# Splitting the GNN neighbour gather into bf16 parts: staged adjacency counts, three-part feature rows, a degree-selected matmul path

A Trainium2 kernel in raw Bass, reviewed for correctness before it was run.

## The reference

~~~python
import numpy as np
import jax
import jax.numpy as jnp
def _softmax(x, axis=-1):
    return jax.nn.softmax(x, axis=axis)
def _gelu(x):
    return jax.nn.gelu(x, approximate=True)
def _silu(x):
    return jax.nn.silu(x)
def _sigmoid(x):
    return jax.nn.sigmoid(x)
def _layernorm(x, axis=-1, eps=1e-05):
    m = jnp.mean(x, axis=axis, keepdims=True)
    v = jnp.var(x, axis=axis, keepdims=True)
    return (x - m) / jnp.sqrt(v + eps)
def _scatter_add(tgt, idx, src, axis=0):
    return tgt.at[idx].add(src)
def _segment_sum(src, seg, n):
    return jax.ops.segment_sum(src, seg, n)
kernel_name = 'mk_gnn_ffn_d1_gnn_r8_aaa181'
def setup_inputs(seed: int=0):
    np.random.seed(seed)
    _w = jnp.asarray
    def _rec_inputs():
        import jax
        import jax.numpy as jnp
        _gk = jax.random.key(seed)
        x = -6.415e-05 + 1 * jax.random.normal(jax.random.fold_in(_gk, 1), (1250, 512), jnp.float32)
        src = jax.random.randint(jax.random.fold_in(_gk, 2), (20000,), 0, 1250, jnp.int32)
        dst = jnp.minimum((1250 * jax.random.uniform(jax.random.fold_in(_gk, 3), (20000,)) ** 2.0).astype(jnp.int32), 9999)
        _o = jnp.argsort(dst, stable=True)
        src = src[_o]
        dst = dst[_o]
        return (x, src, dst)
    x, src, dst = _rec_inputs()
    def _L0_gnn_setup():
        import jax, jax.numpy as jnp
        import numpy as np
        N, E, D_IN, D_H = (2500, 40000, 512, 512)
        ALPHA = 0.1
        LAMBDA = 1.0
        def _gcn2_layer(h, h0, src, dst, norm, w1, w2, b, layer):
            beta = float(np.log(LAMBDA / layer + 1.0))
            x = h * norm
            agg = jax.ops.segment_sum(x[src], dst, num_segments=h.shape[0])
            agg = agg * norm
            f = agg * (1.0 - ALPHA)
            f0 = h0 * ALPHA
            rst = (1.0 - beta) * f + beta * (f @ w1) + (1.0 - beta) * f0 + beta * (f0 @ w2) + b
            return jax.nn.relu(rst)
        key = jax.random.key(seed)
        ks = jax.random.split(key, 12)
        feat = jax.random.normal(ks[0], (N, D_IN), dtype=jnp.float32)
        src = jax.random.randint(ks[1], (E,), 0, N, dtype=jnp.int32)
        dst = jax.random.randint(ks[2], (E,), 0, N, dtype=jnp.int32)
        s = 0.05
        fc_w = jax.random.normal(ks[3], (D_H, D_IN), dtype=jnp.float32) * s
        fc_b = jax.random.normal(ks[4], (D_H,), dtype=jnp.float32) * s
        w1_1 = jax.random.normal(ks[5], (D_H, D_H), dtype=jnp.float32) * s
        w2_1 = jax.random.normal(ks[6], (D_H, D_H), dtype=jnp.float32) * s
        b_1 = jax.random.normal(ks[7], (D_H,), dtype=jnp.float32) * s
        w1_2 = jax.random.normal(ks[8], (D_H, D_H), dtype=jnp.float32) * s
        w2_2 = jax.random.normal(ks[9], (D_H, D_H), dtype=jnp.float32) * s
        b_2 = jax.random.normal(ks[10], (D_H,), dtype=jnp.float32) * s
        return {'feat': feat, 'src': src, 'dst': dst, 'fc_w': fc_w, 'fc_b': fc_b, 'w1_1': w1_1, 'w2_1': w2_1, 'b_1': b_1, 'w1_2': w1_2, 'w2_2': w2_2, 'b_2': b_2}
    _L0_gnn_all = _L0_gnn_setup()
    _L0_gnn_in = {k: v for k, v in _L0_gnn_all.items() if k in ('fc_w', 'fc_b', 'w1_1', 'w2_1', 'b_1', 'w1_2', 'w2_2', 'b_2')}
    del _L0_gnn_all
    def _L0_ffn_setup():
        import jax, jax.numpy as jnp
        import numpy as np
        INPUT_SIZE = 512
        HIDDEN_SIZE = 512
        key = jax.random.key(seed)
        ks = jax.random.split(key, 9)
        B, T, I, H = (64, 512, INPUT_SIZE, HIDDEN_SIZE)
        scale = 1.0 / np.sqrt(I + H)
        x = jax.random.normal(ks[0], (B, T, I), dtype=jnp.float32)
        def lin(kw, kb):
            W = jax.random.uniform(kw, (I + H, H), minval=-scale, maxval=scale, dtype=jnp.float32)
            b = jax.random.uniform(kb, (H,), minval=-scale, maxval=scale, dtype=jnp.float32)
            return (W, b)
        W_f, b_f = lin(ks[1], ks[2])
        W_i, b_i = lin(ks[3], ks[4])
        W_c, b_c = lin(ks[5], ks[6])
        W_o, b_o = lin(ks[7], ks[8])
        return {'x': x, 'W_f': W_f, 'b_f': b_f, 'W_i': W_i, 'b_i': b_i, 'W_c': W_c, 'b_c': b_c, 'W_o': W_o, 'b_o': b_o}
    _L0_ffn_all = _L0_ffn_setup()
    _L0_ffn_in = {k: v for k, v in _L0_ffn_all.items() if k in ('W_f', 'b_f', 'W_i', 'b_i', 'W_c', 'b_c', 'W_o', 'b_o')}
    del _L0_ffn_all
    return {'x': x, 'src': src, 'dst': dst, 'L0_gnn_fc_w': _L0_gnn_in['fc_w'], 'L0_gnn_fc_b': _L0_gnn_in['fc_b'], 'L0_gnn_w1_1': _L0_gnn_in['w1_1'], 'L0_gnn_w2_1': _L0_gnn_in['w2_1'], 'L0_gnn_b_1': _L0_gnn_in['b_1'], 'L0_gnn_w1_2': _L0_gnn_in['w1_2'], 'L0_gnn_w2_2': _L0_gnn_in['w2_2'], 'L0_gnn_b_2': _L0_gnn_in['b_2'], 'L0_ffn_W_f': _L0_ffn_in['W_f'], 'L0_ffn_b_f': _L0_ffn_in['b_f'], 'L0_ffn_W_i': _L0_ffn_in['W_i'], 'L0_ffn_b_i': _L0_ffn_in['b_i'], 'L0_ffn_W_c': _L0_ffn_in['W_c'], 'L0_ffn_b_c': _L0_ffn_in['b_c'], 'L0_ffn_W_o': _L0_ffn_in['W_o'], 'L0_ffn_b_o': _L0_ffn_in['b_o']}
def reference(x, src, dst, L0_gnn_fc_w, L0_gnn_fc_b, L0_gnn_w1_1, L0_gnn_w2_1, L0_gnn_b_1, L0_gnn_w1_2, L0_gnn_w2_2, L0_gnn_b_2, L0_ffn_W_f, L0_ffn_b_f, L0_ffn_W_i, L0_ffn_b_i, L0_ffn_W_c, L0_ffn_b_c, L0_ffn_W_o, L0_ffn_b_o):
    import jax
    import jax.numpy as jnp
    def _L0_gnn_ref(feat, src, dst, fc_w, fc_b, w1_1, w2_1, b_1, w1_2, w2_2, b_2):
        import jax, jax.numpy as jnp
        import numpy as np
        N, E, D_IN, D_H = (2500, 40000, 512, 512)
        ALPHA = 0.1
        LAMBDA = 1.0
        def _gcn2_layer(h, h0, src, dst, norm, w1, w2, b, layer):
            beta = float(np.log(LAMBDA / layer + 1.0))
            x = h * norm
            agg = jax.ops.segment_sum(x[src], dst, num_segments=h.shape[0])
            agg = agg * norm
            f = agg * (1.0 - ALPHA)
            f0 = h0 * ALPHA
            rst = (1.0 - beta) * f + beta * (f @ w1) + (1.0 - beta) * f0 + beta * (f0 @ w2) + b
            return jax.nn.relu(rst)
        n = feat.shape[0]
        h = feat @ fc_w.T + fc_b
        deg = jax.ops.segment_sum(jnp.ones_like(dst, dtype=h.dtype), dst, num_segments=n)
        norm = jnp.clip(deg, 1.0, None) ** (-0.5)
        norm = norm[:, None]
        res = _gcn2_layer(h, h, src, dst, norm, w1_1, w2_1, b_1, layer=1)
        out = _gcn2_layer(res, h, src, dst, norm, w1_2, w2_2, b_2, layer=2)
        return out
    def _L0_ffn_ref(x, W_f, b_f, W_i, b_i, W_c, b_c, W_o, b_o):
        import jax, jax.numpy as jnp
        import numpy as np
        INPUT_SIZE = 512
        HIDDEN_SIZE = 512
        B, T, I = x.shape
        H = W_f.shape[1]
        h0 = jnp.zeros((B, H), dtype=x.dtype)
        c0 = jnp.zeros((B, H), dtype=x.dtype)
        def step(carry, x_t):
            h_prev, c_prev = carry
            combined = jnp.concatenate((x_t, h_prev), axis=1)
            f_t = jax.nn.sigmoid(combined @ W_f + b_f)
            i_t = jax.nn.sigmoid(combined @ W_i + b_i)
            c_tilde = jnp.tanh(combined @ W_c + b_c)
            c_t = f_t * c_prev + i_t * c_tilde
            o_t = jax.nn.sigmoid(combined @ W_o + b_o)
            h_t = o_t * jnp.tanh(c_t)
            return ((h_t, c_t), h_t)
        _, hs = jax.lax.scan(step, (h0, c0), jnp.swapaxes(x, 0, 1))
        return jnp.swapaxes(hs, 0, 1)
    x = x + _L0_gnn_ref(_layernorm(x, axis=-1), src, dst, L0_gnn_fc_w, L0_gnn_fc_b, L0_gnn_w1_1, L0_gnn_w2_1, L0_gnn_b_1, L0_gnn_w1_2, L0_gnn_w2_2, L0_gnn_b_2)
    x = x + _L0_ffn_ref(_layernorm(x, axis=-1)[None], L0_ffn_W_f, L0_ffn_b_f, L0_ffn_W_i, L0_ffn_b_i, L0_ffn_W_c, L0_ffn_b_c, L0_ffn_W_o, L0_ffn_b_o)[0]
    return x
_drawn_inputs = setup_inputs
def setup_inputs(seed=0):
    import zlib
    import numpy as np
    out = dict(_drawn_inputs(seed))
    spreads = {}
    factors = {'L0_gnn_fc_b': 3.595,
     'L0_gnn_w2_1': 5.481,
     'L0_gnn_b_1': 3.331,
     'L0_ffn_W_f': 4.816,
     'L0_ffn_b_f': 64.0,
     'L0_ffn_W_i': 2.897,
     'L0_ffn_b_i': 64.0,
     'L0_ffn_b_c': 7.274,
     'L0_ffn_W_o': 2.81,
     'L0_ffn_b_o': 61.563}
    for name, (base, spread) in spreads.items():
        noise = np.random.default_rng([zlib.crc32(name.encode()), seed]).standard_normal(out[name].shape)
        drawn = base * np.exp(spread * noise) if base else spread * noise
        out[name] = jnp.asarray(drawn.astype(out[name].dtype))
    for name, factor in factors.items():
        out[name] = (out[name] * factor).astype(out[name].dtype)
    return out
~~~

## The kernel before

This version passed the check below.

Parts that the change does not touch are left out, as marked.

~~~python
from contextlib import ExitStack
import math
import concourse.bass as bass
from concourse import mybir
F32 = mybir.dt.float32
BF16 = mybir.dt.bfloat16
I32 = mybir.dt.int32
I16 = mybir.dt.int16
ALU = mybir.AluOpType
ACT = mybir.ActivationFunctionType
AX = mybir.AxisListType
P = 128
BANKS = 8
BANK = 512
ALPHA = 0.1
LAMBDA = 1.0
EPS = 1e-5
def gnn_lstm_kernel(nc, x, src, dst, fc_w, fc_b, w1_1, w2_1, b_1, w1_2, w2_2, b_2,
                    W_f, b_f, W_i, b_i, W_c, b_c, W_o, b_o, out):
    N, D = x.shape
    E = src.shape[0]
    K = D // P
    R = 125
    T = N // R
    EP = E // (2 * R)
    G = 4 * K
    NBLK = [(a, min(BANK, N - a)) for a in range(0, N, BANK)]
    B = len(NBLK)
    PER = BANK // R
    CB = -(-T // PER)
    DEG_AT = (T - PER * (CB - 1)) * R
    HOT = T * R + P - R + 3
    assert T * R == N and EP * 2 * R == E and T % 2 == 0 and EP <= P and 2 * CB < BANKS
    with ExitStack() as ctx:
        def sb(name, shape, dt=F32):
            return ctx.enter_context(nc.sbuf_tensor(name, shape, dt))
        def sem(name):
            return ctx.enter_context(nc.semaphore(name))
        X_AT = 0
        ROWS_AT = X_AT + T * D
        GW_AT = ROWS_AT + T * D
        GNN_W_AT = GW_AT + 2 * K * D
        A_AT = GNN_W_AT + 4 * K * D
        COL_AT = A_AT + T * N
        NORM_AT = COL_AT + 3 * K * N
        SPLIT_AT = ROWS_AT + G * N
        WX_AT = SPLIT_AT + 3 * D
        XT_AT = WX_AT + G * D
        W_AT = XT_AT + K * N
        HALF = K * G * P // 2
        W_END = W_AT + 3 * HALF
        END = max(W_END, NORM_AT + N)
        arena_at = -(-nc.sbuf_base // 32) * 32
        arena = sb("arena", [P, END])
        def region(at, n, parts=P):
            return arena[0:parts, at:at + n]
        xr = region(X_AT, T * D, R).rearrange("p (t d) -> p t d", t=T)
        rows = region(ROWS_AT, T * D, R).rearrange("p (t d) -> p t d", t=T)
        fcw, fct = [region(GW_AT + n * K * D, K * D).rearrange("p (k d) -> p k d", k=K) for n in range(2)]
        w11, w21, w12, w22 = [region(GNN_W_AT + n * K * D, K * D).rearrange("p (k d) -> p k d", k=K)
                              for n in range(4)]
        adj = region(A_AT, T * N, R).rearrange("p (t n) -> p t n", t=T)
        colA, h0T, aggT = [region(COL_AT + n * K * N, K * N).rearrange("p (k n) -> p k n", k=K)
                           for n in range(3)]
        at = [COL_AT]
        def early(n, parts):
            at[0] += n
            assert at[0] <= NORM_AT
            return region(at[0] - n, n, parts)
        edge_i = [early(2 * R, EP).bitcast(I32) for s in range(2)]
        edge_f = [early(2 * R, EP) for s in range(2)]
        edge_c = early(4 * EP, R).rearrange("p (s h e) -> p s h e", s=2, h=2)
        iota = early(HOT // 2, R).bitcast(I16)
        hot_src = [early(HOT // 2, R).bitcast(BF16) for h in range(4)]
        hot_dst = [early((R + 1) // 2, R).bitcast(BF16)[:, 0:R] for h in range(4)]
        zeros = early(BANK // 2, R).bitcast(BF16)
        ones = early(P // 2, R).bitcast(BF16)
        block_at = early(T, EP)
        pair_up = early(1, EP)
        pair_down = early(1, EP)
        reach = early(2, EP)
        meets = early(2 * T, EP).rearrange("p (s t) -> p s t", s=2)
        keys = early(2 * T, EP).rearrange("p (s t) -> p s t", s=2)
        ends = early(2 * T, EP).rearrange("p (s t) -> p s t", s=2)
        span = early(3 * T, 1).rearrange("p (s t) -> p s t", s=3)
        span_up = early(T, 1)
        halves = early(T, 1).bitcast(I32)
        spans = early(3 * T, 1).bitcast(I32).rearrange("p (s t) -> p s t", s=3)
# ... lines 89 to 93 left out
        SLOTS = 3
        split = [region(SPLIT_AT + n * D, D) for n in range(SLOTS)]
        WIN = 418
        WINS = [(a, min(WIN, N - a) if a == 0 else 416) for a in (0, 418, 834)]
        assert sum(w for _, w in WINS) == N
        Q = len(WINS)
        U = Q * K
        OPN = K * (N + 2) // 2
        LIVE = 3
# ... lines 103 to 107 left out
        gate = [region(gates_at + n * 4 * WIN, 4 * WIN).rearrange("p (g n) -> p g n", g=4) for n in range(LIVE)]
        cells = region(cells_at, K * WIN).rearrange("p (k n) -> p k n", k=K)
        hT = region(W_AT + HALF, K * N).rearrange("p (k n) -> p k n", k=K)
        assert W_AT + HALF + K * N <= W_END - OPN
        z4 = zT.rearrange("p (g k) n -> p g k n", g=4)
        wh = region(SPLIT_AT, G * D).rearrange("p (k g d) -> p k g d", k=K, g=4)
        norm_b = region(NORM_AT, N)
        zx_kept = nc.dram_tensor("zx_kept", [P, G * N], F32).ap()
        ident = sb("ident", [P, P])
        ones_f = sb("ones_f", [1, T])
        sums = sb("sums", [P, 2, T])
        minus_mean = sb("minus_mean", [P, T])
        norm_c = sb("norm_c", [P, T])
        bias_r = sb("bias_r", [3 * K + G, P])
        bias = sb("bias", [P, 3 * K + G])
        stats = sb("stats", [P, T, 6])
        mv = sb("mv", [P, T, 2])
        rstd = sb("rstd", [P, T])
        cell = sb("cell", [P, K])
        h_now = sb("h_now", [P, K])
        z_now = sb("z_now", [P, G])
        gates = sb("gates", [P, G])
        ig = sb("ig", [P, K])
        fc = sb("fc", [P, K])
        tc = sb("tc", [P, K])
# ... lines 133 to 136 left out
        ps = ctx.enter_context(nc.psum_tensor("ps", [P, BANKS, BANK], F32))
# ... lines 138 to 146 left out
        edges_turned = sem("edges_turned")
        edges_ready = sem("edges_ready")
        keys_ready = sem("keys_ready")
        ends_ready = sem("ends_ready")
        spans_ready = sem("spans_ready")
        zeros_ready = sem("zeros_ready")
        hot_ready = sem("hot_ready")
        sums_ready = sem("sums_ready")
        means_ready = sem("means_ready")
        squares_ready = sem("squares_ready")
        scale_ready = sem("scale_ready")
        degrees_ready = sem("degrees_ready")
        hot_used = sem("hot_used")
        counted = sem("counted")
        block_out = sem("block_out")
        filled = [sem(f"filled{b}") for b in range(BANKS)]
        emptied = [sem(f"emptied{b}") for b in range(BANKS)]
        chained = sem("chained")
        stat_ready = sem("stat_ready")
        var_ready = sem("var_ready")
        std_ready = sem("std_ready")
        root_ready = sem("root_ready")
        norm_ready = sem("norm_ready")
        cell_step = sem("cell_step")
        hT_ready = sem("hT_ready")
# ... lines 172 to 205 left out
        for name, c in counts.items():
            first[name] = at
            at += c
        def bank(stage, i):
            return ps[:, (first[stage] + i) % BANKS, :]
        def wait_filled(eng, stage, i):
# ... lines 212 to 224 left out
        REST_LIMIT = 2.0 ** -5
        CHANGE_LIMIT = 2.0 ** -15
# ... lines 227 to 233 left out
        A, D_, E_ = 0, 2, 3
# ... lines 235 to 251 left out
        def _(sp):
# ... lines 253 to 261 left out
            for i in range(K * B - BANKS, K * B):
                wait_emptied(sp, "agg2", i)
            for g, w in enumerate((W_f, W_i, W_o, W_c)):
                sp.dma_start(wx[:, :, g, :], w[0:D, :].rearrange("(k p) d -> p k d", p=P)).then_inc(wx_in, 16)
# ... lines 266 to 273 left out
            for i in range(G * B - BANKS, G * B):
                wait_emptied(sp, "z", i)
            sp.dma_start(zx_kept, region(ROWS_AT, G * N)).then_inc(zx_saved, 16)
            sp.wait_ge(zx_saved, 16)
            sp.wait_ge(flag_ready, 1)
            with sp.If(sp.value_load(flag[0:1, 0:1], min_val=0, max_val=1) != 0):
                sp.dma_start(region(ROWS_AT, G * N), zx_kept).then_inc(zx_back, 16)
                for g, w in enumerate((W_f, W_i, W_o, W_c)):
                    sp.dma_start(wh[:, :, g, :], w[D:2 * D, :].rearrange("(k p) d -> p k d", p=P)).then_inc(wh_in, 16)
# ... lines 283 to 288 left out
        def _(pool):
            nc.gpsimd.memset(ident[:, :], 0.0).then_inc(consts, 1)
            nc.gpsimd.iota(iota, [[1, HOT]], base=0, channel_multiplier=0).then_inc(consts, 1)
            for to, pattern, base, step in ((block_at, [[R, T]], 0, 0), (pair_up, [[0, 1]], 1, 1),
                                            (pair_down, [[0, 1]], EP, -1)):
                nc.gpsimd.iota(to, pattern, base=base, channel_multiplier=step,
                               allow_small_or_imprecise_dtypes=True).then_inc(consts, 1)
            nc.gpsimd.memset(ones_f[:, :], 1.0).then_inc(consts, 1)
            nc.gpsimd.memset(ones, 1.0).then_inc(consts, 1)
            pool.wait_ge(consts, 7)
            nc.gpsimd.affine_select(out=ident[:, :], in_=ident[:, :], compare_op=ALU.not_equal, fill=1.0,
                                    base=0, pattern=[[-1, P]], channel_multiplier=1).then_inc(consts, 1)
            pool.wait_ge(keys_ready, 2)
            nc.gpsimd.partition_all_reduce(ends[:, :, :], keys[:, :, :], EP, bass.bass_isa.ReduceOp.max)\
                .then_inc(ends_ready, 1)
            pool.wait_ge(sums_ready, T)
            nc.gpsimd.tensor_scalar(minus_mean[0:R, :], sums[0:R, 0, :], -1.0 / D, 0.0, ALU.mult, ALU.add)\
                .then_inc(means_ready, 1)
            pool.wait_ge(squares_ready, T)
            nc.gpsimd.tensor_scalar(rstd[0:R, :], sums[0:R, 1, :], 1.0 / D, EPS, ALU.mult, ALU.add)\
                .then_inc(var_ready, 1)
            def sweep(s, sw):
                for i in range(U + 1):
                    if i < U:
                        g = gate[i % LIVE][:, :, 0:WINS[i // K][1]]
                        pool.wait_ge(unit_gated, s * (2 * U) + (2 * i + 2))
                        nc.gpsimd.tensor_tensor(g[:, 1, :], g[:, 1, :], g[:, 3, :], ALU.mult).then_inc(ig_ready, 1)
                    if i >= 1:
                        a, w = WINS[(i - 1) // K]
                        j = (i - 1) % K
                        g = gate[(i - 1) % LIVE][:, :, 0:w]
                        pool.wait_ge(tanh_ready, s * U + i)
                        if sw.to is None:
                            nc.gpsimd.tensor_tensor(hT[:, j, a:a + w], g[:, 2, :], g[:, 3, :], ALU.mult)\
                                .then_inc(state_out, 1)
                            pool.wait_ge(state_out, i)
                            nc.gpsimd.tensor_tensor(g[:, 2, :], hT[:, j, a:a + w], oper[A][:, j, 1 + a:1 + a + w],
                                                    ALU.subtract).then_inc(hidden_ready, 1)
                            continue
                        if sw.taken:
                            h, done = g[:, 2, :], hidden_ready
                        else:
                            h, done = oper[sw.to][:, j, 1 + a:1 + a + w], oper_ready
                        nc.gpsimd.tensor_tensor(h, g[:, 2, :], g[:, 3, :], ALU.mult).then_inc(done, 1)
            pool.wait_ge(started, 3)
            all_sweeps(pool, sweep)
        @block.tensor
        def _(pe):
            pe.wait_ge(consts, 8)
            pe.wait_ge(edges_f, 2)
            for s in range(2):
                for h in range(2):
                    mm = nc.tensor.transpose(ps[0:R, BANKS - 1, (2 * s + h) * EP:(2 * s + h + 1) * EP],
                                             edge_f[s][:, h * R:(h + 1) * R], ident[0:EP, 0:EP])
            mm.then_inc(edges_turned, 1)
            pe.wait_ge(zeros_ready, 1)
            pe.wait_ge(spans_ready, 1)
            with pe.Fori(0, T // 2) as np_:
                for half in range(2):
                    n = np_ * 2 + half
                    count = pe.value_load(spans[0:1, 1, bass.ds(n, 1)], min_val=1, max_val=EP // 2)
                    base = pe.value_load(spans[0:1, 2, bass.ds(n, 1)], min_val=0, max_val=T * EP)
                    pe.wait_ge(block_out, n + 1)
                    for b in range(CB):
                        nc.tensor.matmul(ps[:, CB * half + b, 0:DEG_AT + R if b == CB - 1 else PER * R],
# ... lines 354 to 356 left out
                    with pe.Fori(0, count) as i:
                        for k in range(4):
# ... lines 359 to 361 left out
                            for m in range(T):
                                mm = nc.tensor.matmul(ps[:, CB * half + m // PER, m % PER * R:(m % PER + 1) * R],
                                                      hot_src[k][:, m * R:m * R + P], hot_dst[k],
                                                      start=False, stop=False, skip_group_check=True)
                            mm.then_inc(hot_used, 1)
                    nc.tensor.matmul(ps[:, CB * half, 0:1], zeros[:, 0:P], zeros[:, 0:1],
                                     start=False, stop=True, skip_group_check=True).then_inc(counted, 1)
            pe.wait_ge(block_out, T + 2)
            pe.wait_ge(bias_in, 16 * 7)
            fill(nc.tensor.transpose(bank("bias", 0)[:, 0:3 * K + G], bias_r[:, :], ident[0:3 * K + G, 0:3 * K + G]),
# ... lines 372 to 392 left out
                                                 cols[:, k, t * R:(t + 1) * R], ident[:, :])
                    fill(mm, stage, t)
            def dense(stage, pairs):
                for f in range(K):
                    for n, (a, w) in enumerate(NBLK):
                        wait_bank(pe, stage, f * B + n)
                        for j, (wt, cols) in enumerate(pairs):
                            for k in range(K):
                                mm = nc.tensor.matmul(bank(stage, f * B + n)[:, 0:w], wt[:, k, f * P:(f + 1) * P],
                                                      cols[:, k, a:a + w], start=(j + k == 0),
                                                      stop=(j == len(pairs) - 1 and k == K - 1))
                        fill(mm, stage, f * B + n)
            def gather(stage, before):
                for i in range(T):
                    wait_emptied(pe, before, i)
                for f in range(K):
                    for n, (a, w) in enumerate(NBLK):
                        wait_bank(pe, stage, f * B + n)
                        for s in range(T):
                            mm = nc.tensor.matmul(bank(stage, f * B + n)[:, 0:w], rows[:, s, f * P:(f + 1) * P],
                                                  adj[:, s, a:a + w], start=(s == 0), stop=(s == T - 1))
                        fill(mm, stage, f * B + n)
            pe.wait_ge(ln_rows, T)
            to_columns("xT")
            wait_bank(pe, "norm", 0)
            pe.wait_ge(norm_ready, 1)
            for t in range(T):
                mm = nc.tensor.transpose(bank("norm", 0)[0:R, t:t + 1], norm_b[0:1, t * R:(t + 1) * R],
                                         ident[0:1, 0:1])
            fill(mm, "norm", 0)
            for t in range(T):
                wait_emptied(pe, "xT", t)
            dense("h0", [(fct, colA)])
            to_rows("h0r", h0T, [("h0", i) for i in range(K * B)])
            gather("agg1", "h0r")
            pe.wait_ge(folded, 4 * (1 + K))
            for i in range(K * B):
                wait_emptied(pe, "agg1", i)
            dense("res1", [(w11, aggT), (w21, h0T)])
            to_rows("res1r", colA, [("res1", i) for i in range(K * B)])
            gather("agg2", "res1r")
            for i in range(K * B):
                wait_emptied(pe, "agg2", i)
            dense("res2", [(w12, aggT), (w22, h0T)])
            to_rows("res2r", colA, [("res2", i) for i in range(K * B)])
            pe.wait_ge(ln_rows, 2 * T)
            to_columns("x2T")
            pe.wait_ge(wx_in, 16 * 4)
            for t in range(T):
                wait_emptied(pe, "x2T", t)
            for g in range(G):
                for n, (a, w) in enumerate(NBLK):
                    wait_bank(pe, "z", g * B + n)
# ... lines 446 to 450 left out
            def sweep(s, sw):
                for i in range(U if sw.parts else 0):
# ... lines 453 to 457 left out
                    for q in range(4):
                        for n, part in enumerate(sw.parts):
                            for k in range(K):
                                mm = nc.tensor.matmul(ps[:, 4 * (j % 2) + q, 0:w],
                                                      w_part[part][:, k, q, j * P:(j + 1) * P],
                                                      oper[sw.source][:, k, a:a + w], start=(n + k == 0),
                                                      stop=(n == len(sw.parts) - 1 and k == K - 1))
                    mm.then_inc(unit_summed, 1)
            pe.wait_ge(low_ready, 4 * K)
            pe.wait_ge(started, 3)
# ... lines 468 to 470 left out
            pe.wait_ge(worst_ready, 1)
            nc.tensor.transpose(ps[0:1, 0, 0:P], worst[:, 0:1], ident[:, :]).then_inc(worst_turned, 1)
            pe.wait_ge(flag_ready, 1)
            with pe.If(pe.value_load(flag[0:1, 0:1], min_val=0, max_val=1) != 0):
                pe.wait_ge(wh_in, 16 * 4)
                with pe.Fori(0, N) as t:
                    pe.wait_ge(h_ready, t + 2)
                    for g in range(G):
                        for k in range(K):
                            mm = nc.tensor.matmul(ps[:, 0, g:g + 1], wh[:, k, g // K, (g % K) * P:(g % K + 1) * P],
                                                  h_now[:, k:k + 1], start=(k == 0), stop=(k == K - 1))
                    mm.then_inc(gates_ready, 1)
                pe.wait_ge(hT_ready, N)
            to_rows("out", hT, [])
        @block.scalar
        def _(act):
            def roots(n):
                act.wait_ge(var_ready, n)
                nc.scalar.activation(rstd[0:R, :], rstd[0:R, :], ACT.Sqrt).then_inc(std_ready, 1)
            def columns_out(stage, to, func, b):
                for f in range(K):
                    for n, (a, w) in enumerate(NBLK):
                        wait_filled(act, stage, f * B + n)
                        empty(nc.scalar.activation(to[:, f, a:a + w], bank(stage, f * B + n)[:, 0:w], func,
                                                   bias=bias[:, b + f:b + f + 1]), stage, f * B + n)
            act.wait_ge(x_in, 16)
            for t in range(T):
                nc.scalar.activation(rows[:, t, :], xr[:, t, :], ACT.Identity, accum_out=sums[0:R, 0, t:t + 1])\
                    .then_inc(sums_ready, 1)
            act.wait_ge(means_ready, 1)
            act.wait_ge(sums_ready, T)
            for t in range(T):
                nc.scalar.activation(rows[:, t, :], xr[:, t, :], ACT.Square, bias=minus_mean[0:R, t:t + 1],
                                     accum_out=sums[0:R, 1, t:t + 1]).then_inc(squares_ready, 1)
            roots(1)
            with act.Fori(0, T // 2) as np_:
                for half in range(2):
                    n = np_ * 2 + half
                    act.wait_ge(counted, n + 1)
                    for b in range(CB):
                        k = min(PER, T - b * PER)
                        nc.scalar.copy(adj[:, b * PER:b * PER + k, bass.ds(n * R, R)],
                                       ps[0:R, CB * half + b, 0:k * R].rearrange("p (m d) -> p m d", m=k))
                    nc.scalar.copy(norm_b[:, bass.ds(n * R, R)],
                                   ps[:, CB * half + CB - 1, DEG_AT:DEG_AT + R]).then_inc(block_out, 1)
            act.wait_ge(scale_ready, 2)
            for t in range(T):
                nc.scalar.activation(rows[:, t, :], xr[:, t, :], ACT.Identity, bias=minus_mean[0:R, t:t + 1],
                                     scale=rstd[0:R, t:t + 1]).then_inc(ln_rows, 1)
            act.wait_ge(degrees_ready, 1)
            nc.scalar.activation(norm_b, norm_b, ACT.Sqrt).then_inc(root_ready, 1)
            wait_emptied(act, "bias", 0)
            columns_out("h0", h0T, ACT.Identity, 0)
            columns_out("res1", colA, ACT.Relu, K)
            columns_out("res2", colA, ACT.Relu, 2 * K)
            roots(2)
            for t in range(T):
                wait_filled(act, "x2T", t)
                empty(nc.scalar.copy(xT[:, :, t * R:(t + 1) * R],
                                     bank("x2T", t)[:, 0:K * R].rearrange("p (k r) -> p k r", k=K)), "x2T", t)
            m = 0
            for g in range(0, G, 2):
                for n, (a, w) in enumerate(NBLK):
                    wait_filled(act, "z", g * B + n)
                    empty(nc.scalar.activation(zT[:, g, a:a + w], bank("z", g * B + n)[:, 0:w], ACT.Identity,
                                               bias=bias[:, 3 * K + g:3 * K + g + 1]), "z", g * B + n)
                    if m < 4 * K:
                        act.wait_ge(piece_in[m % SLOTS], 16 * (m // SLOTS + 1))
                        nc.scalar.copy(w_part[0][:, m // 4, m % 4, :], split[m % SLOTS]).then_inc(high_ready, 1)
                    if 1 <= m <= 4 * K:
                        act.wait_ge(rest_ready, m)
                        nc.scalar.copy(w_part[1][:, (m - 1) // 4, (m - 1) % 4, :], split[(m - 1) % SLOTS])\
                            .then_inc(mid_ready, 1)
                    m += 1
            def squared(l):
                g = gate[l % LIVE][:, :, 0:WINS[l // K][1]]
                act.wait_ge(rest_taken, l + 1)
                nc.scalar.activation(g[:, 3, :], g[:, 2, :], ACT.Square, accum_out=change[:, 0, l:l + 1])
                nc.scalar.activation(g[:, 1, :], g[:, 0, :], ACT.Square, accum_out=change[:, 1, l:l + 1])\
                    .then_inc(oper_ready, 1)
            def sweep(s, sw):
                for i in range(U + 1):
                    if i < U:
                        a, w = WINS[i // K]
                        g = gate[i % LIVE][:, :, 0:w]
                        if sw.parts:
                            act.wait_ge(z_added, s * U + (i + 3 - U))
                        elif i >= LIVE:
                            act.wait_ge(oper_ready, i - LIVE + 1)
                        if sw.keep:
                            act.wait_ge(oper_ready, s * U + (i - LIVE + 1))
                        z = g if sw.parts and not sw.keep else z4[:, :, i % K, a:a + w]
                        nc.scalar.activation(g[:, 0:3, :], z[:, 0:3, :], ACT.Sigmoid).then_inc(unit_gated, 1)
                        nc.scalar.activation(g[:, 3, :], z[:, 3, :], ACT.Tanh).then_inc(unit_gated, 1)
                    if i >= 1:
                        w = WINS[(i - 1) // K][1]
                        act.wait_ge(cells_ready, s * U + i)
                        nc.scalar.activation(gate[(i - 1) % LIVE][:, 3, 0:w], cells[:, (i - 1) % K, 0:w],
                                             ACT.Tanh).then_inc(tanh_ready, 1)
                    if i >= 2 and sw.to is None:
                        squared(i - 2)
                if sw.to is None:
                    squared(U - 1)
            act.wait_ge(started, 3)
            for i in range(G * B - BANKS, G * B):
                wait_emptied(act, "z", i)
            all_sweeps(act, sweep)
            act.wait_ge(flag_ready, 1)
            with act.If(act.value_load(flag[0:1, 0:1], min_val=0, max_val=1) != 0):
                with act.Fori(0, N) as t:
                    act.wait_ge(z_ready, t + 1)
                    nc.scalar.activation(gates[:, 0:3 * K], z_now[:, 0:3 * K], ACT.Sigmoid).then_inc(act_ready, 1)
                    nc.scalar.activation(gates[:, 3 * K:G], z_now[:, 3 * K:G], ACT.Tanh).then_inc(act_ready, 1)
                    act.wait_ge(c_ready, t + 1)
                    nc.scalar.activation(tc[:, :], cell[:, :], ACT.Tanh).then_inc(tc_ready, 1)
        @block.vector
        def _(dve):
            link_n = [0]
            def link(ins):
                link_n[0] += 1
                ins.then_inc(chained, 1)
                dve.wait_ge(chained, link_n[0])
            def normalize(n):
                for t in range(T):
                    nc.vector.bn_stats(stats[0:R, t, :], xr[:, t, :]).then_inc(stat_ready, 1)
                dve.wait_ge(stat_ready, T)
                for t in range(T):
                    ins = nc.vector.bn_aggr(mv[0:R, t, :], stats[0:R, t, :])
                link(ins)
                nc.vector.tensor_scalar(rstd[0:R, :], mv[0:R, :, 1], EPS, None, ALU.add).then_inc(var_ready, 1)
                dve.wait_ge(std_ready, n)
                link(nc.vector.reciprocal(rstd[0:R, :], rstd[0:R, :]))
                for t in range(T):
                    nc.vector.tensor_scalar(rows[:, t, :], xr[:, t, :], mv[0:R, t, 0:1], rstd[0:R, t:t + 1],
                                            ALU.subtract, ALU.mult).then_inc(ln_rows, 1)
            def rows_out(stage):
                for t in range(T):
                    wait_filled(dve, stage, t)
                    empty(nc.vector.tensor_scalar(rows[:, t, :], bank(stage, t)[0:R, :], norm_c[0:R, t:t + 1],
                                                  None, ALU.mult), stage, t)
            def sums_out(stage):
                for f in range(K):
                    for n, (a, w) in enumerate(NBLK):
                        wait_filled(dve, stage, f * B + n)
                        empty(nc.vector.scalar_tensor_tensor(
                            out=aggT[:, f, a:a + w], in0=bank(stage, f * B + n)[:, 0:w], scalar=1.0 - ALPHA,
                            in1=norm_b[:, a:a + w], op0=ALU.mult, op1=ALU.mult), stage, f * B + n)
            dve.wait_ge(edges_in, 32)
            for s in range(2):
                nc.vector.tensor_copy(edge_f[s], edge_i[s]).then_inc(edges_f, 1)
            nc.vector.memset(zeros[:, :], 0.0).then_inc(zeros_ready, 1)
            for n in range(2):
                nc.vector.memset(change[:, n, :], 0.0).then_inc(block_out, 1)
            for n in range(4):
                nc.vector.memset(hot_src[n], 0.0).then_inc(hot_used, 1)
# ... lines 626 to 631 left out
            link(nc.vector.tensor_tensor(meets[:, 0, :], meets[:, 0, :], meets[:, 1, :], ALU.mult))
            nc.vector.tensor_scalar(keys[:, 0, :], meets[:, 0, :], pair_up, None, ALU.mult).then_inc(keys_ready, 1)
            nc.vector.tensor_scalar(keys[:, 1, :], meets[:, 0, :], pair_down, None, ALU.mult).then_inc(keys_ready, 1)
            dve.wait_ge(edges_turned, 1)
            nc.vector.tensor_copy(edge_c.rearrange("p s h e -> p (s h e)"),
                                  ps[0:R, BANKS - 1, 0:4 * EP]).then_inc(edges_ready, 1)
            dve.wait_ge(ends_ready, 1)
            link(nc.vector.tensor_scalar(ends[0:1, 0, :], ends[0:1, 0, :], 1.0, None, ALU.max))
# ... lines 640 to 661 left out
                        e = nc.s_assert_within(first_pair + i * 2 + k // 2, 0, EP - 1,
                                               skip_runtime_bounds_check_because="a span ends at the last pair")
                        nc.vector.tensor_scalar(hot_dst[k], iota[:, bass.ds(n * R, R)],
                                                edge_c[:, 1, k % 2, bass.ds(e, 1)], None, ALU.is_equal)
                        nc.vector.tensor_scalar(hot_src[k], iota, edge_c[:, 0, k % 2, bass.ds(e, 1)], None,
                                                ALU.is_equal).then_inc(hot_ready, 1)
            dve.wait_ge(std_ready, 1)
            nc.vector.reciprocal(rstd[0:R, :], rstd[0:R, :]).then_inc(scale_ready, 1)
            dve.wait_ge(scale_ready, 1)
            nc.vector.tensor_tensor(minus_mean[0:R, :], minus_mean[0:R, :], rstd[0:R, :], ALU.mult)\
                .then_inc(scale_ready, 1)
            dve.wait_ge(block_out, T + 2)
            nc.vector.tensor_scalar(norm_b, norm_b, 1.0, None, ALU.max).then_inc(degrees_ready, 1)
            wait_filled(dve, "bias", 0)
            empty(nc.vector.tensor_copy(bias[:, :], bank("bias", 0)[:, 0:3 * K + G]), "bias", 0)
            for o in range(K):
                wait_filled(dve, "fct", o)
                empty(nc.vector.tensor_copy(fct[:, :, o * P:(o + 1) * P],
                                            bank("fct", o).rearrange("p (k d) -> p k d", k=K)), "fct", o)
            dve.wait_ge(root_ready, 1)
            nc.vector.reciprocal(norm_b, norm_b).then_inc(norm_ready, 1)
            for t in range(T):
                wait_filled(dve, "xT", t)
                empty(nc.vector.tensor_copy(colA[:, :, t * R:(t + 1) * R],
                                            bank("xT", t)[:, 0:K * R].rearrange("p (k r) -> p k r", k=K)), "xT", t)
            wait_filled(dve, "norm", 0)
            ins = nc.vector.tensor_copy(norm_c[0:R, :], bank("norm", 0)[0:R, 0:T])
            empty(ins, "norm", 0)
            wait_emptied(dve, "norm", 0)
            dve.wait_ge(w_in, 16 * 5)
            n = 0
            for layer, pair in ((1, (w11, w21)), (2, (w12, w22))):
                beta = math.log(LAMBDA / layer + 1.0)
                for w, c in zip(pair, (1.0, ALPHA)):
                    nc.vector.tensor_scalar(w, w, c * beta, None, ALU.mult).then_inc(folded, 1)
                    n += 1
                    dve.wait_ge(folded, n)
                    for k in range(K):
                        d = w[:, k, k * P:(k + 1) * P]
                        nc.vector.scalar_tensor_tensor(out=d, in0=ident[:, :], scalar=c * (1.0 - beta), in1=d,
                                                       op0=ALU.mult, op1=ALU.add).then_inc(folded, 1)
                        n += 1
            dve.wait_ge(norm_ready, 1)
            rows_out("h0r")
            sums_out("agg1")
            rows_out("res1r")
            sums_out("agg2")
            for t in range(T):
                wait_filled(dve, "res2r", t)
                empty(nc.vector.tensor_tensor(xr[:, t, :], xr[:, t, :], bank("res2r", t)[0:R, :], ALU.add),
                      "res2r", t)
            for t in range(T):
                wait_emptied(dve, "res2r", t)
            normalize(2)
            m = 0
            for g in range(1, G, 2):
                for n, (a, w) in enumerate(NBLK):
                    wait_filled(dve, "z", g * B + n)
# ... lines 720 to 722 left out
                    if m < 4 * K:
                        dve.wait_ge(high_ready, m + 1)
                        nc.vector.tensor_tensor(split[m % SLOTS], split[m % SLOTS],
                                                w_part[0][:, m // 4, m % 4, :], ALU.subtract).then_inc(rest_ready, 1)
                    if 1 <= m <= 4 * K:
                        l = m - 1
                        dve.wait_ge(mid_ready, m)
                        nc.vector.tensor_tensor(w_part[2][:, l // 4, l % 4, :], split[l % SLOTS],
                                                w_part[1][:, l // 4, l % 4, :], ALU.subtract).then_inc(low_ready, 1)
                    m += 1
            for i in range(G * B - BANKS, G * B):
# ... lines 734 to 740 left out
            def sweep(s, sw):
                for i in range(U + 2):
                    if i < U and sw.parts:
# ... lines 744 to 748 left out
                        nc.vector.tensor_tensor(z if sw.keep else gate[i % LIVE][:, :, 0:w], z,
                                                ps[:, half:half + 4, 0:w], ALU.add).then_inc(z_added, 1)
                    if 1 <= i <= U:
                        l = i - 1
# ... lines 753 to 759 left out
                        nc.vector.tensor_tensor_scan(cells[:, j, 0:w], g[:, 0, :], g[:, 1, :],
                                                     0.0 if l < K else cells[:, j, last - 1:last],
                                                     ALU.mult, ALU.add).then_inc(cells_ready, 1)
                    if i >= 2 and sw.taken:
                        l = i - 2
# ... lines 765 to 826 left out
_INS = ["x", "src", "dst", "L0_gnn_fc_w", "L0_gnn_fc_b", "L0_gnn_w1_1", "L0_gnn_w2_1", "L0_gnn_b_1",
        "L0_gnn_w1_2", "L0_gnn_w2_2", "L0_gnn_b_2", "L0_ffn_W_f", "L0_ffn_b_f", "L0_ffn_W_i", "L0_ffn_b_i",
        "L0_ffn_W_c", "L0_ffn_b_c", "L0_ffn_W_o", "L0_ffn_b_o"]
def kernel(**inputs):
# ... lines 831 to 836 left out
    for name in _INS:
        a = np.ascontiguousarray(inputs[name])
        arrays[f"in_{name}"] = a
        args.append(nc.dram_tensor(f"in_{name}", a.shape, mb.dt.from_np(a.dtype), kind="ExternalInput").ap())
    out = nc.dram_tensor("out_0", inputs["x"].shape, mb.dt.float32, kind="ExternalOutput").ap()
# ... lines 842 to 844 left out
~~~

## The change

The change replaces the fp32 matmuls of the neighbour gather with bf16 matmuls that keep fp32-like accuracy. Each normalised feature row is split into three bf16 parts, shared out over ScalarE, VectorE and GpSimd. The adjacency counts are staged in fp32, and GpSimd splits them into a high and a low bf16 part. When no degree exceeds 256 the high count part is exact, so three products suffice; otherwise a runtime flag selects all six.

~~~diff
--- before.py
+++ after.py
@@ -58,9 +58,13 @@
         rows = region(ROWS_AT, T * D, R).rearrange("p (t d) -> p t d", t=T)
         fcw, fct = [region(GW_AT + n * K * D, K * D).rearrange("p (k d) -> p k d", k=K) for n in range(2)]
         w11, w21, w12, w22 = [region(GNN_W_AT + n * K * D, K * D).rearrange("p (k d) -> p k d", k=K)
                               for n in range(4)]
-        adj = region(A_AT, T * N, R).rearrange("p (t n) -> p t n", t=T)
+        adj = [region(A_AT + n * T * N // 2, T * N // 2, R).bitcast(BF16).rearrange("p (t n) -> p t n", t=T)
+               for n in range(2)]
+        row_part = [region(ROWS_AT + n * T * D // 2, T * D // 2, R).bitcast(BF16)
+                    .rearrange("p (t d) -> p t d", t=T) for n in range(3)]
+        left = [region(ROWS_AT + 3 * T * D // 2 + n * D, D, R) for n in range(2)]
         colA, h0T, aggT = [region(COL_AT + n * K * N, K * N).rearrange("p (k n) -> p k n", k=K)
                            for n in range(3)]
         at = [COL_AT]
         def early(n, parts):
@@ -72,8 +76,9 @@
         edge_c = early(4 * EP, R).rearrange("p (s h e) -> p s h e", s=2, h=2)
         iota = early(HOT // 2, R).bitcast(I16)
         hot_src = [early(HOT // 2, R).bitcast(BF16) for h in range(4)]
         hot_dst = [early((R + 1) // 2, R).bitcast(BF16)[:, 0:R] for h in range(4)]
+        block_counts = [early(N, R) for h in range(2)]
         zeros = early(BANK // 2, R).bitcast(BF16)
         ones = early(P // 2, R).bitcast(BF16)
         block_at = early(T, EP)
         pair_up = early(1, EP)
@@ -116,8 +121,10 @@
         ident = sb("ident", [P, P])
         ones_f = sb("ones_f", [1, T])
         sums = sb("sums", [P, 2, T])
         minus_mean = sb("minus_mean", [P, T])
+        many = sb("many", [P, 1])
+        many_flag = sb("many_flag", [1, 1], I32)
         norm_c = sb("norm_c", [P, T])
         bias_r = sb("bias_r", [3 * K + G, P])
         bias = sb("bias", [P, 3 * K + G])
         stats = sb("stats", [P, T, 6])
@@ -155,8 +162,14 @@
         means_ready = sem("means_ready")
         squares_ready = sem("squares_ready")
         scale_ready = sem("scale_ready")
         degrees_ready = sem("degrees_ready")
+        many_ready = sem("many_ready")
+        counts_high = sem("counts_high")
+        counts_split = sem("counts_split")
+        part1_ready = sem("part1_ready")
+        part2_ready = sem("part2_ready")
+        part3_ready = sem("part3_ready")
         hot_used = sem("hot_used")
         counted = sem("counted")
         block_out = sem("block_out")
         filled = [sem(f"filled{b}") for b in range(BANKS)]
@@ -306,8 +319,23 @@
                 .then_inc(means_ready, 1)
             pool.wait_ge(squares_ready, T)
             nc.gpsimd.tensor_scalar(rstd[0:R, :], sums[0:R, 1, :], 1.0 / D, EPS, ALU.mult, ALU.add)\
                 .then_inc(var_ready, 1)
+            for half in range(2):
+                nc.gpsimd.memset(block_counts[half], 0.0).then_inc(counts_split, 1)
+            with pool.Fori(0, T // 2) as np_:
+                for half in range(2):
+                    n = np_ * 2 + half
+                    pool.wait_ge(block_out, n + 3)
+                    block_ = block_counts[half].rearrange("p (m d) -> p m d", m=T)
+                    high, low = [a[:, :, bass.ds(n * R, R)] for a in adj]
+                    nc.gpsimd.tensor_copy(high, block_).then_inc(counts_high, 1)
+                    pool.wait_ge(counts_high, n + 1)
+                    nc.gpsimd.tensor_tensor(low, block_, high, ALU.subtract).then_inc(counts_split, 1)
+            for n in range(2 * T):
+                pool.wait_ge(part2_ready, n + 1)
+                nc.gpsimd.tensor_tensor(row_part[2][:, n % T, :], left[n % 2], row_part[1][:, n % T, :],
+                                        ALU.subtract).then_inc(part3_ready, 1)
             def sweep(s, sw):
                 for i in range(U + 1):
                     if i < U:
                         g = gate[i % LIVE][:, :, 0:WINS[i // K][1]]
@@ -401,18 +429,35 @@
                                 mm = nc.tensor.matmul(bank(stage, f * B + n)[:, 0:w], wt[:, k, f * P:(f + 1) * P],
                                                       cols[:, k, a:a + w], start=(j + k == 0),
                                                       stop=(j == len(pairs) - 1 and k == K - 1))
                         fill(mm, stage, f * B + n)
-            def gather(stage, before):
-                for i in range(T):
-                    wait_emptied(pe, before, i)
-                for f in range(K):
-                    for n, (a, w) in enumerate(NBLK):
-                        wait_bank(pe, stage, f * B + n)
+            def gather(stage, n_before):
+                with pe.If(pe.value_load(many_flag[0:1, 0:1], min_val=0, max_val=1) != 0):
+                    pe.wait_ge(part3_ready, n_before + T)
+                    for i in range(K * B):
+                        f, (a, w) = i // B, NBLK[i % B]
+                        wait_bank(pe, stage, i)
                         for s in range(T):
-                            mm = nc.tensor.matmul(bank(stage, f * B + n)[:, 0:w], rows[:, s, f * P:(f + 1) * P],
-                                                  adj[:, s, a:a + w], start=(s == 0), stop=(s == T - 1))
-                        fill(mm, stage, f * B + n)
+                            for m in range(6):
+                                mm = nc.tensor.matmul(bank(stage, i)[:, 0:w],
+                                                      row_part[m // 2][:, s, f * P:(f + 1) * P],
+                                                      adj[m % 2][:, s, a:a + w], start=(s == 0 and m == 0),
+                                                      stop=(s == T - 1 and m == 5))
+                        fill(mm, stage, i)
+                with pe.Else():
+                    for f in range(K):
+                        for n in range(B):
+                            wait_bank(pe, stage, f * B + n)
+                        for s in range(T):
+                            pe.wait_ge(part3_ready, n_before + s + 1)
+                            for m in range(3):
+                                for n, (a, w) in enumerate(NBLK):
+                                    mm = nc.tensor.matmul(bank(stage, f * B + n)[:, 0:w],
+                                                          row_part[m][:, s, f * P:(f + 1) * P],
+                                                          adj[0][:, s, a:a + w], start=(s == 0 and m == 0),
+                                                          stop=(s == T - 1 and m == 2))
+                                    if s == T - 1 and m == 2:
+                                        fill(mm, stage, f * B + n)
             pe.wait_ge(ln_rows, T)
             to_columns("xT")
             wait_bank(pe, "norm", 0)
             pe.wait_ge(norm_ready, 1)
@@ -423,15 +468,17 @@
             for t in range(T):
                 wait_emptied(pe, "xT", t)
             dense("h0", [(fct, colA)])
             to_rows("h0r", h0T, [("h0", i) for i in range(K * B)])
-            gather("agg1", "h0r")
+            pe.wait_ge(many_ready, 1)
+            pe.wait_ge(counts_split, T + 2)
+            gather("agg1", 0)
             pe.wait_ge(folded, 4 * (1 + K))
             for i in range(K * B):
                 wait_emptied(pe, "agg1", i)
             dense("res1", [(w11, aggT), (w21, h0T)])
             to_rows("res1r", colA, [("res1", i) for i in range(K * B)])
-            gather("agg2", "res1r")
+            gather("agg2", T)
             for i in range(K * B):
                 wait_emptied(pe, "agg2", i)
             dense("res2", [(w12, aggT), (w22, h0T)])
             to_rows("res2r", colA, [("res2", i) for i in range(K * B)])
@@ -492,8 +539,19 @@
                     for n, (a, w) in enumerate(NBLK):
                         wait_filled(act, stage, f * B + n)
                         empty(nc.scalar.activation(to[:, f, a:a + w], bank(stage, f * B + n)[:, 0:w], func,
                                                    bias=bias[:, b + f:b + f + 1]), stage, f * B + n)
+            def parts_out(stage):
+                for t in range(T):
+                    wait_filled(act, stage, t)
+                    nc.scalar.activation(row_part[0][:, t, :], bank(stage, t)[0:R, :], ACT.Copy,
+                                         scale=norm_c[0:R, t:t + 1]).then_inc(part1_ready, 1)
+                    if t:
+                        second_part(stage, t - 1)
+                second_part(stage, T - 1)
+            def second_part(stage, t):
+                wait_emptied(act, stage, t)
+                nc.scalar.copy(row_part[1][:, t, :], left[t % 2]).then_inc(part2_ready, 1)
             act.wait_ge(x_in, 16)
             for t in range(T):
                 nc.scalar.activation(rows[:, t, :], xr[:, t, :], ACT.Identity, accum_out=sums[0:R, 0, t:t + 1])\
                     .then_inc(sums_ready, 1)
@@ -506,12 +564,13 @@
             with act.Fori(0, T // 2) as np_:
                 for half in range(2):
                     n = np_ * 2 + half
                     act.wait_ge(counted, n + 1)
+                    act.wait_ge(counts_split, n + 1)
                     for b in range(CB):
                         k = min(PER, T - b * PER)
-                        nc.scalar.copy(adj[:, b * PER:b * PER + k, bass.ds(n * R, R)],
-                                       ps[0:R, CB * half + b, 0:k * R].rearrange("p (m d) -> p m d", m=k))
+                        nc.scalar.copy(block_counts[half][:, b * PER * R:(b * PER + k) * R],
+                                       ps[0:R, CB * half + b, 0:k * R])
                     nc.scalar.copy(norm_b[:, bass.ds(n * R, R)],
                                    ps[:, CB * half + CB - 1, DEG_AT:DEG_AT + R]).then_inc(block_out, 1)
             act.wait_ge(scale_ready, 2)
             for t in range(T):
@@ -520,9 +579,12 @@
             act.wait_ge(degrees_ready, 1)
             nc.scalar.activation(norm_b, norm_b, ACT.Sqrt).then_inc(root_ready, 1)
             wait_emptied(act, "bias", 0)
             columns_out("h0", h0T, ACT.Identity, 0)
+            wait_emptied(act, "norm", 0)
+            parts_out("h0r")
             columns_out("res1", colA, ACT.Relu, K)
+            parts_out("res1r")
             columns_out("res2", colA, ACT.Relu, 2 * K)
             roots(2)
             for t in range(T):
                 wait_filled(act, "x2T", t)
@@ -602,13 +664,17 @@
                 link(nc.vector.reciprocal(rstd[0:R, :], rstd[0:R, :]))
                 for t in range(T):
                     nc.vector.tensor_scalar(rows[:, t, :], xr[:, t, :], mv[0:R, t, 0:1], rstd[0:R, t:t + 1],
                                             ALU.subtract, ALU.mult).then_inc(ln_rows, 1)
-            def rows_out(stage):
+            def left_out(stage, n_before):
                 for t in range(T):
-                    wait_filled(dve, stage, t)
-                    empty(nc.vector.tensor_scalar(rows[:, t, :], bank(stage, t)[0:R, :], norm_c[0:R, t:t + 1],
-                                                  None, ALU.mult), stage, t)
+                    n = n_before + t
+                    dve.wait_ge(part1_ready, n + 1)
+                    if n >= 2:
+                        dve.wait_ge(part3_ready, n - 1)
+                    empty(nc.vector.scalar_tensor_tensor(out=left[t % 2], in0=bank(stage, t)[0:R, :],
+                                                         scalar=norm_c[0:R, t:t + 1], in1=row_part[0][:, t, :],
+                                                         op0=ALU.mult, op1=ALU.subtract), stage, t)
             def sums_out(stage):
                 for f in range(K):
                     for n, (a, w) in enumerate(NBLK):
                         wait_filled(dve, stage, f * B + n)
@@ -670,8 +736,10 @@
             dve.wait_ge(scale_ready, 1)
             nc.vector.tensor_tensor(minus_mean[0:R, :], minus_mean[0:R, :], rstd[0:R, :], ALU.mult)\
                 .then_inc(scale_ready, 1)
             dve.wait_ge(block_out, T + 2)
+            link(nc.vector.tensor_reduce(many[:, :], norm_b, AX.X, ALU.max))
+            nc.vector.tensor_scalar(many_flag[:, :], many[0:1, :], 256.0, None, ALU.is_gt).then_inc(many_ready, 1)
             nc.vector.tensor_scalar(norm_b, norm_b, 1.0, None, ALU.max).then_inc(degrees_ready, 1)
             wait_filled(dve, "bias", 0)
             empty(nc.vector.tensor_copy(bias[:, :], bank("bias", 0)[:, 0:3 * K + G]), "bias", 0)
             for o in range(K):
@@ -701,11 +769,11 @@
                         nc.vector.scalar_tensor_tensor(out=d, in0=ident[:, :], scalar=c * (1.0 - beta), in1=d,
                                                        op0=ALU.mult, op1=ALU.add).then_inc(folded, 1)
                         n += 1
             dve.wait_ge(norm_ready, 1)
-            rows_out("h0r")
+            left_out("h0r", 0)
             sums_out("agg1")
-            rows_out("res1r")
+            left_out("res1r", T)
             sums_out("agg2")
             for t in range(T):
                 wait_filled(dve, "res2r", t)
                 empty(nc.vector.tensor_tensor(xr[:, t, :], xr[:, t, :], bank("res2r", t)[0:R, :], ALU.add),
~~~

## The check

The check is the build for the chip, then a run in the instruction-level simulator with its race detector on. The run must end, and the outputs must be finite and agree with the reference within bounds. The ways it can end:

A. it passes
B. a data race: two accesses to the same memory (SBUF, PSUM or DRAM) that nothing orders, a PSUM bank conflict among them
C. a semaphore race: a wait that different increments can meet, or an increment or clear that is not ordered with a wait and can change what the wait sees
D. deadlock or hang: instructions wait on each other for ever, whether the build finds the cycle, the simulator stops, or the run times out
E. NaN or inf turns up in an output or on the way
F. wrong values: finite, but they differ from the reference by more than the check allows
G. a read of memory that was never written or still holds another tile's data, or an access out of bounds
H. the build refuses the kernel: no space, an operand or instruction that the hardware rules do not allow, or a check of the builder such as low-precision accumulation
I. the chip stops the program with an error

## The review, before the run

Numbers: N=1250, T=10, R=125, K=4, B=3, EP=80, HOT=1256.

**`block_counts` (least trusted).** It comes from `early`, which lends out the space of `colA`, `h0T` and `aggT`.
- Offsets from COL_AT: edge_i and edge_f end at 1000, edge_c at 1320, iota at 1948, hot_src at 4460, hot_dst at 4712.
- `block_counts[0]` is therefore 4712–5962 and `block_counts[1]` is 5962–7212.
- `colA` is 0–5000 and `h0T` is 5000–10000, so the staging buffers lie under the tail of `colA` (k=3, columns 962 and up) and the start of `h0T`.

Reuse inside the loop is sound. ACT waits `act.wait_ge(counts_split, n + 1)`; with two memset credits, block n-2 has been read before its buffer is refilled. Pool waits `block_out, n + 3`, which is two DVE memsets plus ACT's n+1 blocks.

The end of the loop is not closed. ACT's last wait is `counts_split >= 10`, meaning two memsets and blocks 0–7. Pool's reads of blocks 8 and 9 raise it to 11 and 12. The only wait for 12 is PE's `pe.wait_ge(counts_split, T + 2)`, placed after `dense("h0", ...)` and `to_rows("h0r", ...)`.

Before that wait:
- DVE writes `colA` from "xT". From t=7 on this covers words of `block_counts[0]`. The chain behind it is block_out, scale_ready, ln_rows, PE and filled, with nothing from Pool's blocks 8 or 9.
- ACT's `columns_out("h0", h0T, ...)` writes the rest of `block_counts[0]` and all of `block_counts[1]`. Its f=0, n=1 tile covers 5512–6024 and so already reaches the second buffer. It waits only for the filled bank.

Pool's `tensor_copy(high, block_)` and the subtract for block 9 therefore have no happens-before edge to these writes. Even if ACT's earlier wait happened to see 11, block 9 stays uncovered. In time Pool probably finishes first: two 1250-element operations against ten normalising activations, transposes and a dense stage. Values would then be right, but an order-based detector reports a write after an unordered read. The omitted lines are unchanged and cannot wait on the new semaphores.

**Split adjacency.** `low` waits on `counts_high`. PE's wait for 12 covers both halves before any gather. Safe.

**`row_part` and `left`.** Parts 0 and 1 cover `rows` exactly; part 2 and `left` cover fcw/fct. The first writes follow `wait_filled` of h0r, which PE fills after its "xT" transposes of rows and its last use of fct. The second layer's writes follow res1r, after agg1. Safe.

**`left` double buffer.** DVE waits `part3_ready, n - 1`, so Pool's operation n-2 is done; that operation waited on ACT's second part n-2. Both readers are covered.

**PSUM.** DVE reads an h0r bank only after `part1_ready`, so ACT and DVE do not meet there, and the bank is released after both reads. No collision.

**Deadlock.** ACT runs part1(t), then second(t-1). left(2) needs Pool operation 0, which needs second(0), issued before part1(2). There is no cycle. Each branch makes all twelve bank fills once.

**Flag.** Node 0 has about 20000·√(1/1250) ≈ 566 edges, above 256, so the six-product branch runs. The reduce is linked before `many_flag`, and PE waits on `many_ready`.

**Numerics.** Three bf16 parts carry about 24 bits and the counts are exact, with fp32 accumulation. `start` is set only at s=0, m=0. Safe.

**Space and legality.** The early total is near 7700 of 15000 words. The arena is about 208.5 KB, and the two small new tensors fit. Mixed fp32/bf16 subtraction on Pool is already used with `oper`. Dynamic bf16 offsets are element-aligned, as the Trainium skill's SBUF page requires.

Chances: A 0.14, B 0.74, C 0.02, D 0.03, E 0.01, F 0.02, G 0.01, H 0.03, I 0.00.
Forecast: B.

## The result

The version failed with a data race.

~~~text
RaceCondition: Single-core race (core 0)
WRITE(arena) without proper synchronization with prior op READ(arena) which is Pool instruction #38, but this WRITE is only synchronized with Pool instructions through #36.
Prior Instruction I-209 :  PL TensorTensor out=[dt.bfloat16@arena_set:R[Pool_tmp_214][[104272, 125], [1250, 10], [1, 125]]] in=[dt.float32@arena_set+39740:[[52136, 125], [1, 1250]], dt.bfloat16@arena_set:R[Pool_tmp_204][[104272, 125], [1250, 10], [1, 125]]] op=AluOpType.subtract  update:S[counts_split]++1
Current Instruction I-8375 : DVE TensorCopy wait:S[filled4]>=2 out=[dt.float32@arena_set+35903:[[52136, 128], [1250, 4], [1, 125]]] in=[dt.float32@ps_set+2048:[[4096, 128], [1, 500]]]  update:S[emptied4]++1
~~~

## The repair

A later version passed the same check. Against the failing version:

~~~diff
--- before.py
+++ after.py
@@ -742,18 +742,19 @@
             nc.vector.tensor_scalar(norm_b, norm_b, 1.0, None, ALU.max).then_inc(degrees_ready, 1)
             wait_filled(dve, "bias", 0)
             empty(nc.vector.tensor_copy(bias[:, :], bank("bias", 0)[:, 0:3 * K + G]), "bias", 0)
             for o in range(K):
                 wait_filled(dve, "fct", o)
                 empty(nc.vector.tensor_copy(fct[:, :, o * P:(o + 1) * P],
                                             bank("fct", o).rearrange("p (k d) -> p k d", k=K)), "fct", o)
             dve.wait_ge(root_ready, 1)
             nc.vector.reciprocal(norm_b, norm_b).then_inc(norm_ready, 1)
+            dve.wait_ge(counts_split, T + 2)
             for t in range(T):
                 wait_filled(dve, "xT", t)
                 empty(nc.vector.tensor_copy(colA[:, :, t * R:(t + 1) * R],
                                             bank("xT", t)[:, 0:K * R].rearrange("p (k r) -> p k r", k=K)), "xT", t)
             wait_filled(dve, "norm", 0)
             ins = nc.vector.tensor_copy(norm_c[0:R, :], bank("norm", 0)[0:R, 0:T])
             empty(ins, "norm", 0)
             wait_emptied(dve, "norm", 0)
             dve.wait_ge(w_in, 16 * 5)
~~~

## Why

**The fault.** `block_counts` is carved out by `early`, so it lies under `colA` and `h0T`, which are written later. GpSimd reads it in each trip of its loop. Before those two regions are overwritten, nothing waits for GpSimd's last two blocks.

**The addresses.** COL_AT = 5120 + 5120 + 4096 + 8192 + 12500 = 35028. The message's read starts at 39740, which is 4712 words past COL_AT. That is `block_counts[0]`, words 4712 to 5962. The write starts at 35903, which is 875 = 7·125 words past COL_AT. It is therefore DVE's `colA` copy for "xT" with t=7. Its k=3 row covers words 3·1250 + 875 = 4625 to 4750 and overlaps the buffer in 38 words. The t=6 copy ends at 4625 and touches none of it, so t=7 is the first copy that can conflict.

**The counts.** `counts_split` gets 2 from the memsets and 1 from the subtract of each block, so block n's subtract brings it to n + 3. ACT waits `act.wait_ge(counts_split, n + 1)`, and at n=9 this asks for 10, which is block 7's subtract. The subtracts of blocks 8 and 9 bring the count to 11 and 12. Only `pe.wait_ge(counts_split, T + 2)` asks for those, and it stands after `dense("h0", ...)` and `to_rows("h0r", ...)`.

**The chain to the write.** ACT leaves its loop and issues the normalising activations that raise `ln_rows`. PE waits for T of them, transposes and fills banks. DVE waits for the bank and writes `colA`. The latest knowledge of GpSimd on this chain is block 7's subtract.

`block_counts[0]` is read by even blocks, and block 8 is the only even one after 7, so the reported read belongs to n=8. "Only synchronized with Pool instructions through #36" fits this: #36 is block 7's subtract, and block 8's copy and subtract follow as #37 and #38. GpSimd's own numbering was not counted from its first instruction.

**A second exposed pair.** ACT's `columns_out("h0", h0T, ...)` overwrites the rest of `block_counts[0]` and all of `block_counts[1]`, which blocks 8 and 9 read. No edge orders these in the failing version either. The message does not reach them; this rests on the code.

**The repair.** One line does it: `dve.wait_ge(counts_split, T + 2)`, placed before the "xT" copies. It asks for 12, so every GpSimd read of both staging buffers is complete before DVE's first write to `colA`.

It orders ACT's writes as well. DVE's "xT" copies release their banks after the wait. PE waits `wait_emptied(pe, "xT", t)` for every t before `dense("h0", ...)`, and ACT writes `h0T` only after that stage fills its banks.

This is a true ordering of the reads before the reuse, so it cures the fault and does not merely silence the checker. The diff holds no other change. PE's own wait for T + 2 was present before and could not help, because it comes after both overwrites.

**Not settled.** No run shows whether block 8 would have been overwritten in time, nor what the output values of the failing version would have been.

## On a chip

It could do harm: the engines run independent streams joined only by semaphores (Trainium skill, "Trainium Architecture — The Big Picture"), so a late GpSimd would read feature values where block 8's or 9's counts stood and put them in the adjacency without any error. By the code's order ten activations and the transposes lie between ACT's last block and the first overwrite, so GpSimd may usually finish first; nothing shown measures that margin.

## The review in hindsight

The review forecast the right letter. The deciding step was to set the last wait against the last increments: "ACT's last wait is `counts_split >= 10`, meaning two memsets and blocks 0–7". It then asked which instruction waits for 11 and 12, and found only PE's wait after both overwrites. Its overlay offsets (4712–5962) and its "From t=7 on" match the tool's message word for word in address.

There is one imprecision. An earlier line names blocks 8 and 9, but the closing statement, which covers both DVE's and ACT's writes, names only block 9: "the subtract for block 9 therefore have no happens-before edge to these writes". Block 9 has half 1 and reads `block_counts[1]`, words 5962 to 7212, while `colA` ends at word 5000. DVE's `colA` writes can only hit `block_counts[0]`, so their victim is block 8, as reported. Block 9 is exposed only to ACT's later `h0T` writes. Matching each write range to the half it covers would have shown this from the offsets already worked out.

## What to carry to other kernels

When a staging buffer is placed in space that a later phase overwrites, look past the loop's own double-buffer waits to its last trips. From those waits alone, a producer that waits for the release of the block two trips earlier does not learn that the final two blocks were read. Find the wait that covers the last trips' reads, here one that asks for the full final count, and check that it comes, in the writing engine's own code order or through a chain of semaphores, before every write to any region under the buffer. A full-count wait on another engine that comes after such a write does not order the reads before it.
